# A change to a kernel

A Trainium2 kernel in raw Bass. Each change is traced through the code before it is run; then its result is given, and at the end why.

## The inputs

The reference program's inputs, by name, type and shape:

~~~text
x: float32 [4, 1024, 256]
ctx_1024: float32 [4, 77, 256]
L0_xattn_Wq: float32 [256, 1024]
L0_xattn_bq: float32 [1024]
L0_xattn_Wk: float32 [256, 1024]
L0_xattn_bk: float32 [1024]
L0_xattn_Wv: float32 [256, 1024]
L0_xattn_bv: float32 [1024]
L0_xattn_Wo: float32 [1024, 256]
L0_xattn_bo: float32 [256]
L0_xattn_gamma: float32 [256]
L0_xattn_beta: float32 [256]
L0_ffn_Wg: float32 [256, 32]
L0_ffn_W1: float32 [32, 256, 128]
L0_ffn_W2: float32 [32, 128, 256]
L0_ffn_W3: float32 [32, 256, 128]
L0_ffn_Ws1: float32 [256, 256]
L0_ffn_Ws2: float32 [256, 256]
L0_ffn_Ws3: float32 [256, 256]
~~~

## The kernel

This version passes the check below. Parts that the changes do not touch are left out, as marked.

~~~python
import itertools
from contextlib import ExitStack
import concourse.bass as bass
from concourse import mybir
F32 = mybir.dt.float32
BF16 = mybir.dt.bfloat16
U8 = mybir.dt.uint8
I32 = mybir.dt.int32
U32 = mybir.dt.uint32
ALU = mybir.AluOpType
ACT = mybir.ActivationFunctionType
AX = mybir.AxisListType.X
P = 128
BANK = 512
RSQRT_SEED = 0x5F3759DF
NEWTON = 3
RSQRT_OPS = 3 + 3 * NEWTON
def attention_moe_kernel(nc, x, ctx, Wq, bq, Wk, bk, Wv, bv, Wo, bo, gamma, beta,
                         Wg, W1, W2, W3, Ws1, Ws2, Ws3, out):
    B, S, D = x.shape
    SK = ctx.shape[1]
    HD = Wq.shape[1]
    DH = 64
    NH = HD // DH
    E, _, H = W1.shape
    HS = Ws1.shape[1]
    TOPK = 4
    EPS_LN, EPS_ATT = 1e-5, 1e-3
    T = B * S
    KC = D // P
    HP = HD // P
    HK = NH * SK
    CK = (HK + P - 1) // P
    HKP = CK * P
    BK = B * SK
    HB = BANK // SK
    SB = -(-NH // HB)
    TG = 4
    GT = TG * P
    NT = T // P
    NG = NT // TG
    CAP = 4 * T * TOPK // E
    REG = CAP + P
    DUMMY = E * REG
# ... lines 45 to 57 left out
    EW = 3 * D
    EARLY = 5
# ... lines 60 to 63 left out
    xt = x.rearrange("b s d -> (b s) d")
# ... lines 65 to 69 left out
    with ExitStack() as stack:
        def sb(name, shape, dt=F32, scope=stack):
            return scope.enter_context(nc.sbuf_tensor(name, shape, dt))
        def sem(name):
            return stack.enter_context(nc.semaphore(name))
        big = sb("big", [P, E * EW])
        ew = big[:, :].rearrange("p (e n) -> p e n", e=E)
        a_at = EARLY * EW
        AVO = KC * HK + CK * D
        avo = big[:, a_at:a_at + B * AVO].rearrange("p (b n) -> p b n", b=B)
        A = avo[:, :, 0:KC * HK].rearrange("p b (k n) -> p k b n", k=KC)
# ... lines 81 to 87 stand in the diff
        onesb = sb("onesb", [P, P], BF16)
        iota_e = sb("iota_e", [P, E])
# ... lines 90 to 95 left out
        ln1 = sb("ln1", [P, NT, 2])
        ln1g = sb("ln1g", [P, 2, TG, 2])
# ... lines 98 to 100 left out
        gamma_b = sb("gamma_b", [P, D])
        beta_b = sb("beta_b", [P, D])
        zero = sb("zero", [P, D])
        filler = sb("filler", [P, ROW])
        dummy_rows = sb("dummy_rows", [P, ROW])
# ... lines 106 to 111 stand in the diff
        wk_sb = sb("wk_sb", [P, KC, HD], scope=p0)
        wv_sb = sb("wv_sb", [P, KC, HD], scope=p0)
        wo_sb = sb("wo_sb", [P, HP, D], scope=p0)
        NB = 3 * HP + KC
        bias_rows = sb("bias_rows", [NB, P], scope=p0)
# ... lines 117 to 120 left out
        wq_shift = sb("wq_shift", [P, HP], scope=p0)
        wqT = sb("wqT", [P, HP, D], scope=p0)
        kT = sb("kT", [P, HP, BK], scope=p0)
        vT = sb("vT", [P, HP, BK], scope=p0)
# ... lines 125 to 131 stand in the diff
        sm = sb("sm", [P, 2, HKP])
        pT = sb("pT", [P, 2, CK, P])
        as_k = "p t d -> p (t d)"
        xg_mid = [early[:, i, :, :].rearrange(as_k).rearrange("p (k n) -> p k n", k=KC) for i in range(2)]
# ... lines 136 to 143 left out
        upto = sb("upto", [P, E, E])
# ... lines 145 to 152 left out
        xnT = sb("xnT", [P, 2, KC, P], scope=p1)
        nmax = sb("nmax", [P, 2, NH], scope=p1)
        ssum = sb("ssum", [P, 2, NH], scope=p1)
        sinv = sb("sinv", [P, 2, NH], scope=p1)
# ... lines 157 to 198 left out
        base = sb("base", [P, NT, D])
# ... lines 200 to 212 left out
        def bank(i, n=1):
            return psum[:, i * BANK:(i + n) * BANK]
        scores_ps, pt_ps, o_ps, m_ps = bank(0, 3), bank(3, 3), bank(6), bank(7)
        def head_scores(h0, h1):
            at = h0 // HB * BANK + h0 % HB * SK
            return scores_ps[:, at:at + (h1 - h0) * SK]
        s = {n: sem(n) for n in """consts_raw consts upto_raw upto_ready
            ld_ctx ld_bias ld_wq ld_wk ld_wv ld_wo ld_bc ld_small ld_xs weights ld_base zeroed filled dummy_filled
            p0_psum p0_act p0_dve bo_h_ready bq_ready voT_padded wq_shift_ready wq_shifted
            ln1_stats ln1_aggr ln1_step ln1_ready ln1g_ready pad_ready
            xn_ready xt_psum xnT_sbuf scores_psum nmax_ready exped inverted probs_ready
            pt_psum pT_sbuf out_psum res_ready res_stats mv2_ready scaled_ready ln2_step xb_ready x2_ready
# ... lines 225 to 227 left out
            slot_e_ready picked_ready slotf_ready slot_ready pairs_e_ready rows_of_y_ready pair_ready weights_ready
            count_psum tab_step fill_ready tab_psum tab_ready
            s_psum s_silu s_gated z_psum z_added
            xbT_psum xbT_sbuf eh_psum eg_ready eh_ready ehT_psum ehT_sbuf yrow_ready eo_psum eo_ready
            ysum_step""".split()}
        ld_xin = [sem(f"ld_xin{t}") for t in range(TG)]
        ld_xres = [sem(f"ld_xres{p}") for p in range(2)]
        lists_ready = [sem(f"lists_ready{p}") for p in range(2)]
        x2_stored = [sem(f"x2_stored{p}") for p in range(2)]
        ld_xg = [sem(f"ld_xg{p}") for p in range(2)]
        ld_x = [sem(f"ld_xblk{i}") for i in range(NX)]
        scattered = [sem(f"scattered{i}") for i in range(NX)]
        ld_x2g = [sem(f"ld_x2g{p}") for p in range(2)]
        base_stored = [sem(f"base_stored{p}") for p in range(2)]
        ld_xg_end = sem("ld_xg_end")
        ld_y = [sem(f"ld_y{p}") for p in range(RING)]
        stored = [sem(f"stored{p}") for p in range(RING)]
        def wait(eng, name, n):
            if not isinstance(n, int) or n > 0:
                eng.wait_ge(s[name] if isinstance(name, str) else name, n)
# ... lines 248 to 263 left out
        def num(j, p, t=None):
            return j * 2 + p if t is None else j * (2 * TG) + (p * TG + t)
        def wrap(n, size):
            return n % size
        def phase1(eng, step, first=1):
# ... lines 269 to 292 left out
        def packed_table(eng, name, row, n):
            assert n // PACK % 2 == 0
            regs = [eng.alloc_register(f"{name}{k}") for k in range(2)]
            def load_turn(i):
                values = {0: eng.snap(regs[0], min_val=0, max_val=2 ** 31 - 1)} if not isinstance(i, int) or i else {}
                def of_block(q):
                    w, byte = (q + PACK) // PACK, (q + PACK) % PACK
                    if w not in values:
                        eng.reg_load([regs[w % 2]], tabp[row:row + 1, bass.ds(i * (n // PACK) + w, 1)])
                        values[w] = eng.snap(regs[w % 2], min_val=0, max_val=2 ** 31 - 1)
# ... lines 303 to 310 stand in the diff
        products += [("a", d, 2 * j + i) for j in range(HP) for d in range(KC) for i in range(2)]
        for d in range(KC):
# ... lines 313 to 322 stand in the diff
                last = max((moved_by[e].index(q) for q in qs if mover[q] == e), default=None)
# ... lines 324 to 330 stand in the diff
            eng.wait_ge(s["p0_dve"], len(moved_by["dve"]))
        def phase1_over(eng):
# ... lines 333 to 337 left out
            eng.wait_ge(s["xnT_sbuf"], NT + 1)
        SP_FILLS, ACT_FILLS = 21, 26
        def fill_lists(eng, parts):
            regs = [eng.alloc_register(f"fill{parts[0][0]}_{k}") for k in range(max(e1 - e0 for e0, e1 in parts))]
            for e0, e1 in parts:
                eng.reg_load(regs[:e1 - e0], fill_at[0:1, e0:e1])
                for r in regs[:e1 - e0]:
                    at = eng.snap(r, min_val=0, max_val=DUMMY - P)
                    eng.dma_start(lists[bass.ds(at, P), :].rearrange("(a b) n -> a (b n)", a=16),
                                  lists[FILLER:FILLER + P, :].rearrange("(a b) n -> a (b n)", a=16)
                                  ).then_inc(s["filled"], 16)
# ... lines 349 to 355 left out
            return 4 if g < MID else 4 + 2 * (g % 2)
# ... lines 357 to 387 stand in the diff
                        at = (2 * k + i) * H
# ... lines 389 to 401 stand in the diff
                    load_x(jn, pn, t)
                if live(j, p):
                    sp.dma_start(y_d[bass.ds(num(j, p, t) * GT, GT), :].rearrange("(p r) d -> p r d", p=P),
                                 zero[:, :].unsqueeze(1).to_broadcast([P, TG, D])).then_inc(s["zeroed"], 16)
# ... lines 406 to 472 left out
            def load_turn(i):
# ... lines 474 to 477 left out
                for q in range(NX):
                    at = sp.snap(first_row[q], min_val=0, max_val=DUMMY)
# ... lines 480 to 519 left out
        def _(pool):
# ... lines 521 to 537 left out
            for rows_sb, at in ((filler, YPAIRS), (dummy_rows, YPAIRS + E * P)):
                pool.iota(rows_sb[:, Y_AT:W_AT], [[P, E]], base=at, channel_multiplier=1, **kw).then_inc(s["consts_raw"], 1)
            pool.affine_select(out=ident[:, :], in_=ident[:, :], compare_op=ALU.not_equal, fill=1.0, base=0,
                               pattern=[[-1, P]], channel_multiplier=1).then_inc(s["consts_raw"], 1)
            pool.affine_select(out=before[:, :], in_=before[:, :], compare_op=ALU.is_gt, fill=0.0, base=0,
# ... lines 543 to 554 stand in the diff
                    tt, k = i // TOPK, i % TOPK
                    pool.indirect_dma_start(
# ... lines 557 to 562 stand in the diff
                    wait(pool, "rows_of_y_ready", num(jh, ph) + 1)
# ... lines 564 to 566 left out
                if live(j, p):
                    wait(pool, "inverted", num(j, p, t) + 1)
                    e3 = sm[:, t % 2, 0:HK].rearrange("p (h k) -> p h k", h=NH)
                    pool.tensor_tensor(e3, e3, sinv[:, t % 2, :].unsqueeze(2).to_broadcast([P, NH, SK]), ALU.mult
                                       ).then_inc(s["probs_ready"], 1)
# ... lines 572 to 594 left out
        def p0_copy(eng, dst, src, bias=None):
# ... lines 596 to 602 left out
        def p0_move(e, q):
            src, kind = p0_bank(q), q[0]
            if kind == "bias":
                return p0_copy(e, biasT[:, :], src[:, 0:NB])
            if kind == "ctx":
                return p0_copy(e, ctxT[:, :, q[1] * SK:(q[1] + 1) * SK],
                               src[:, 0:KC * SK].rearrange("p (k n) -> p k n", k=KC))
            if kind == "wq":
                return nc.scalar.activation(wqT[:, q[1], :], src[:, 0:D], ACT.Copy, accum_out=wq_sum[:, q[1]:q[1] + 1])
            if kind == "k":
                return p0_copy(e, kT[:, q[1], :], src[:, 0:BK], biasT[:, HP + q[1]:HP + q[1] + 1])
            if kind == "v":
                return p0_copy(e, vT[:, q[1], :], src[:, 0:BK], biasT[:, 2 * HP + q[1]:2 * HP + q[1] + 1])
            if kind == "a":
                return p0_copy(e, A[:, q[1], :, q[2] * SK:(q[2] + 1) * SK],
                               src[:, 0:BK].rearrange("p (b n) -> p b n", b=B))
            if kind == "vo":
                return p0_copy(e, voT[:, :, q[2] * SK:(q[2] + 1) * SK],
                               src[:, 0:BK].rearrange("p (b n) -> p b n", b=B), bo_h[:, q[1]:q[1] + 1])
            if kind == "voT":
                _, d, b, c = q
                n = min(4, CK - c)
                return p0_copy(e, VO[:, b, c:c + n, d * P:(d + 1) * P],
                               src[:, 0:n * P].rearrange("p (c n) -> p c n", c=n))
# ... lines 627 to 639 stand in the diff
                wait(act, ld_xin[t], (num(j, p) + 1) * 16)
                nc.scalar.activation(xn[:, t, :], xin[:, t, :], ACT.Identity, scale=ln1g[:, p, t, 0:1],
                                     bias=ln1g[:, p, t, 1:2]).then_inc(s["xn_ready"], 1)
            def move_xnT(j, p, t):
                wait(act, "scores_psum", (num(j, p, t) - 1) * SB)
                wait(act, "xt_psum", num(j, p, t) + 1)
                nc.scalar.activation(xnT[:, t % 2, :, :].rearrange("p k n -> p (k n)"), pt_ps[:, HKP:HKP + D], ACT.Copy
                                     ).then_inc(s["xnT_sbuf"], 1)
            def move_xn2T(jh, ph, half, ps=m_ps):
                g = num(jh, ph)
                wait(act, "xn2T_stored", g * 16)
# ... lines 651 to 661 stand in the diff
                wait(act, "prefix_psum", g + 1)
# ... lines 663 to 673 left out
            def make_rows(jr, pr, tiles):
                for tt in tiles:
                    wait(act, lists_ready[pr], jr * (16 * TG * TOPK))
                    wait(act, "nmr3_ready", num(jr, pr) + 1)
# ... lines 678 to 688 stand in the diff
                                                bias=nmax[:, t % 2, h:h + 1], accum_out=ssum[:, t % 2, h:h + 1])
                    if h % HB == HB - 1 or h == NH - 1:
                        last.then_inc(s["exped"], 1)
            def move_pT(j, p, t):
                m = num(j, p, t)
                for c in range(0, CK, 4):
                    wait(act, "out_psum", m - 1)
                    wait(act, "pt_psum", m * 3 + (c // 4 + 1))
# ... lines 697 to 703 stand in the diff
                jx, px, tx = tile_ago(j, p, t, -2)
# ... lines 705 to 771 left out
        def rsqrt(dve, name, base, var, eps, w):
            def after(i):
                dve.wait_ge(s[name], base + i)
            nc.vector.tensor_scalar(w[:, 0, :], var, eps, None, ALU.add).then_inc(s[name], 1)
            after(1)
            nc.vector.tensor_scalar(w[:, 1, :].bitcast(I32), w[:, 0, :].bitcast(I32), 1, None, ALU.logical_shift_right
                                    ).then_inc(s[name], 1)
            after(2)
            nc.vector.tensor_scalar(w[:, 2, :].bitcast(I32), w[:, 1, :].bitcast(I32), -1.0, float(RSQRT_SEED),
                                    ALU.mult, ALU.add).then_inc(s[name], 1)
            for k in range(NEWTON):
                after(3 + 3 * k)
                nc.vector.tensor_tensor(w[:, 3, :], w[:, 2, :], w[:, 2, :], ALU.mult).then_inc(s[name], 1)
                after(4 + 3 * k)
                nc.vector.scalar_tensor_tensor(w[:, 1, :], w[:, 3, :], -0.5, w[:, 0, :], ALU.mult, ALU.mult
                                               ).then_inc(s[name], 1)
                after(5 + 3 * k)
                nc.vector.scalar_tensor_tensor(w[:, 2, :], w[:, 1, :], 1.5, w[:, 2, :], ALU.add, ALU.mult
                                               ).then_inc(s[name], 1)
        @block.vector
        def _(dve):
# ... lines 793 to 799 stand in the diff
            def shift_wq():
                dve.wait_ge(s["p0_act"], moved_by["act"].index(("wq", HP - 1)) + 1)
                dve.wait_ge(s["bq_ready"], 1)
                nc.vector.scalar_tensor_tensor(wq_shift[:, :], wq_sum[:, :], -1.0 / D, bq_d[:, :], ALU.mult, ALU.add
                                               ).then_inc(s["wq_shift_ready"], 1)
                dve.wait_ge(s["wq_shift_ready"], 1)
                for j in range(HP):
# ... lines 807 to 820 stand in the diff
                        p0_moved(dve, ("bias",))
# ... lines 822 to 849 stand in the diff
            tops_due = counter(dve, "top_ready", 3 * TG, TG)
# ... lines 851 to 855 left out
            def second_center(jh, ph):
                g = num(jh, ph)
                for t in range(TG):
                    wait(dve, "mv2_ready", g * TG + (t + 1))
                    wait(dve, "x2_ready", (g - 1) * TG + (t + 1))
                    nc.vector.scalar_tensor_tensor(scaled[:, t, :], res[:, t, :], mv2[:, t, 0:1], gamma_b[:, :],
                                                   ALU.subtract, ALU.mult).then_inc(s["scaled_ready"], 1)
# ... lines 863 to 955 left out
            def place(jh, ph):
# ... lines 957 to 971 left out
                nc.vector.tensor_reduce(slotf[:, :, :], picked[:, :, :, :], AX, ALU.add).then_inc(s["slotf_ready"], 1)
                wait(dve, "slotf_ready", g + 1)
                nc.vector.tensor_scalar(slot[:, ph, :, :], slotf[:, :, :], trash_p[:, 0:1], None, ALU.add
# ... lines 975 to 994 stand in the diff
                if t == 1 and live(*ago(j, p, -1)) and live(j, p):
                    group_ln1(*ago(j, p, -1))
# ... lines 997 to 1007 left out
                jm, pm, tm = tile_ago(j, p, t, 2)
                if live(jm, pm):
# ... lines 1010 to 1015 left out
                    nc.vector.bn_stats(st2[:, tm, :], res[:, tm, :]).then_inc(s["res_stats"], 1)
                if t == 0 and live(*g2):
                    g = num(*g2)
                    wait(dve, "xn2T_stored", g * 16)
                    wait(dve, "xn2T_psum", g * 2 + 2)
# ... lines 1021 to 1029 stand in the diff
                    third_norm(*g1)
            phase1(dve, step, 2)
            drain(step, 0, 1)
            def shared_gate(g, c):
# ... lines 1034 to 1036 left out
                nc.vector.tensor_tensor(sh_out[:, c, :], sg_in[:, c, :], bank(2 + c), ALU.mult).then_inc(s["s_gated"], 1)
            def add_shared(g):
                wait(dve, ld_x2g[g % 2], 32 if g != 1 else 16)
                for half in range(2):
                    wait(dve, "z_psum", g * 2 + (half + 1))
                    to = x2g[g][:, 2 * half:2 * half + 2, :].rearrange("p t d -> p (t d)")
                    nc.vector.tensor_tensor(to, to, bank(4 + half), ALU.add).then_inc(s["z_added"], 1)
# ... lines 1044 to 1089 left out
            expert, first, at, row, row1, past_end, turn_e, turned = (tabw[:, i, :] for i in range(8))
# ... lines 1091 to 1125 left out
            def sum_group(g):
# ... lines 1127 to 1130 left out
                so_far, done = terms[0], sums_upto[g] - len(terms) + 1
# ... lines 1132 to 1166 left out
        def _(pe):
            mm = nc.tensor.matmul
            def transpose(out, in_):
                n = in_.shape[0]
                return nc.tensor.transpose(out, in_, ident[0:n, 0:n])
            def product(q):
                ps, kind = p0_bank(q), q[0]
                if kind == "bias":
                    pe.wait_ge(s["ld_bias"], 64)
                    return transpose(ps[:, 0:NB], bias_rows[:, :])
                if kind == "ctx":
                    pe.wait_ge(s["ld_ctx"], 16)
# ... lines 1179 to 1181 left out
                if kind == "wq":
                    pe.wait_ge(s["ld_wq"], 16)
                    for k in range(KC):
                        last = transpose(ps[:, k * P:(k + 1) * P], wq_sb[:, k, q[1] * P:(q[1] + 1) * P])
# ... lines 1186 to 1192 stand in the diff
                                  stop=k == KC - 1)
                    return last
                if kind == "a":
                    _, d, h = q
                    half = slice(h % 2 * DH, (h % 2 + 1) * DH)
# ... lines 1198 to 1201 left out
                if kind == "vo":
                    _, d, h = q
                    half = slice(h % 2 * DH, (h % 2 + 1) * DH)
                    pe.wait_ge(s["ld_wo"], 16)
# ... lines 1206 to 1210 left out
                p0_moved(pe, *[("vo", d, h) for h in range(NH)])
# ... lines 1212 to 1233 stand in the diff
                        last = transpose(ps[:, (k * 2 + tt) * P:(k * 2 + tt + 1) * P],
                                         rows[:, pr, half * 2 + tt, k * P:(k + 1) * P])
                last.then_inc(s["xn2T_psum"], 1)
            def make_logits(tt):
                for k in range(KC):
                    last = mm(m_ps[:, tt * E:(tt + 1) * E], xn2T[:, k, tt * P:(tt + 1) * P], wg[:, k, :],
                              start=k == 0, stop=k == KC - 1)
# ... lines 1241 to 1257 stand in the diff
                    wait(pe, "earlier_ready", num(j2, p2))
# ... lines 1259 to 1271 left out
                jm, pm, tm = tile_ago(j, p, t, 1)
                jn, pn, tn = tile_ago(j, p, t, -1)
                if live(jn, pn) and live(j, p):
                    wait(pe, "pT_sbuf", (n - 1) * 3)
                    transpose_x(jn, pn, tn).then_inc(s["xt_psum"], 1)
                jo, po, to = tile_ago(j, p, t, 2)
                if live(jo, po):
                    m = num(jo, po, to)
                    wait(pe, "res_ready", m)
                    for c in range(CK):
                        if c % 4 == 0:
                            wait(pe, "pT_sbuf", m * 3 + (c // 4 + 1))
                        last = mm(o_ps[:, 0:D], pT[:, to % 2, c, :], VO[:, bass.ds(batch(jo, po), 1), c, :],
                                  start=c == 0, stop=c == CK - 1)
                    last.then_inc(s["out_psum"], 1)
                if t == 0 and live(j2, p2):
                    wait(pe, "xn2T_sbuf", num(j2, p2) * 2 + 1)
# ... lines 1289 to 1302 stand in the diff
                        last = make_logits(tt)
# ... lines 1304 to 1306 left out
            pe.wait_ge(s["exped"], NT * SB)
            pe.wait_ge(s["pT_sbuf"], NT * 3)
            pe.wait_ge(s["xnT_sbuf"], NT + 1)
# ... lines 1310 to 1419 left out
def kernel(**inputs):
# ... lines 1421 to 1430 left out
    shape = inputs["x"].shape
# ... lines 1432 to 1435 left out
~~~

## The check

Each version is built for the chip and then run in the instruction-level simulator with its race detector on. The run must end, and the outputs must be finite and agree with the reference within bounds. A version can fail by a data race, a semaphore race, a deadlock, NaN or inf, wrong values, a read of memory that it has not written, or a refusal by the build. The simulator fills memory that was never written with NaN and refuses most reads of bytes that still belong to an earlier tile.

## Change 1, to the kernel above

~~~diff
--- before.py
+++ after.py
@@ -81,7 +81,7 @@
         VO = avo[:, :, KC * HK:AVO].rearrange("p b (c n) -> p b c n", c=CK)
         MIDDLE = (a_at + (B - 1) * AVO) // EW
         wq_sb = big[:, 0:KC * HD].rearrange("p (k n) -> p k n", k=KC)
-        xs = big[:, KC * HD:KC * HD + TG * D].rearrange("p (t d) -> p t d", t=TG)
+        xs = [big[:, KC * HD:KC * HD + TG * D].rearrange("p (t d) -> p t d", t=TG)]
         assert KC * HD + TG * D <= a_at and a_at + B * AVO <= E * EW
         ident = sb("ident", [P, P])
         before = sb("before", [P, P], BF16)
@@ -106,6 +106,8 @@
         pair = sb("pair", [P, TG, TOPK])
         before_sum = sb("before_sum", [P, 2, E], BF16)
         early = sb("early", [P, 3, TG, D])
+        xs += [early[:, i, :, :] for i in range(3)]
+        NXS = len(xs)
         p0 = ExitStack()
         ctx_sb = sb("ctx_sb", [SK, B, D], scope=p0)
         ctxT = sb("ctxT", [P, KC, BK], scope=p0)
@@ -125,7 +127,7 @@
         voT = sb("voT", [P, B, HKP], scope=p0)
         st1 = sb("st1", [P, NT, 6], scope=p0)
         mv1 = sb("mv1", [P, NT, 2], scope=p0)
-        nw1 = sb("nw1", [P, 4, NT], scope=p0)
+        nw1 = sb("nw1", [P, 2, 4, NT // 2], scope=p0)
         p0.close()
         xin = sb("xin", [P, TG, D])
         xn = sb("xn", [P, TG, D])
@@ -303,8 +305,8 @@
                     return ((values[w] >> (8 * byte)) & (E - 1)).with_bounds(min_val=0, max_val=E - 1)
                 return of_block
             return load_turn
-        products = [("bias",)]
-        products += [("ctx", b) for b in range(B)]
+        products = [("ctx", b) for b in range(B)]
+        products += [("bias",)]
         products += [("k", j) for j in range(HP)]
         products += [("wq", j) for j in range(HP)]
         products += [("v", j) for j in range(HP)]
@@ -313,10 +315,22 @@
             products += [("vo", d, h) for h in range(NH)]
             products += [("voT", d, b, c) for b in range(B) for c in range(0, CK, 4)]
         number = {q: i for i, q in enumerate(products)}
-        mover = {q: "dve" if i % 2 else "act" for i, q in enumerate(products)}
-        norm_at = ("vo", 1, 1)
-        mover.update({("vo", 1, h): "act" for h in range(2, 8)})
+        mover = {q: "act" if i % 2 else "dve" for i, q in enumerate(products)}
         mover.update({("wq", j): "act" for j in range(HP)})
+        firsts = [("vo", 0, 0), ("voT", 0, 0, 0), ("vo", 1, 0), ("voT", 1, 0, 0)]
+        begins = [number[q] for q in firsts] + [len(products)]
+        for part in (1, 3):
+            for i, q in enumerate(products[begins[part]:begins[part + 1]]):
+                mover[q] = "act" if i % 3 == 0 else "dve"
+        banks = {q: number[q] % 8 for q in products[:begins[0]]}
+        for i, q in enumerate(products[begins[0]:begins[1]]):
+            banks[q] = (3, 4, 6, 7, 0, 1, 2)[i % 7] if i < 7 else (3, 4, 6, 7)[(i - 7) % 4]
+        for i, q in enumerate(products[begins[1]:]):
+            banks[q] = (3, 4, 6, 7)[(i + 1) % 4]
+        held, bank_of = {}, {}
+        for q in products:
+            held[q] = bank_of.get(banks[q])
+            bank_of[banks[q]] = q
         moved_by = {e: [q for q in products if mover[q] == e] for e in ("act", "dve")}
         def p0_moved(eng, *qs):
             for e in ("act", "dve"):
@@ -324,7 +338,7 @@
                 if last is not None:
                     eng.wait_ge(s["p0_" + e], last + 1)
         def p0_bank(q):
-            return bank(number[q] % 8)
+            return bank(banks[q])
         def phase0_over(eng):
             eng.wait_ge(s["ln1_ready"], 1)
             eng.wait_ge(s["p0_act"], len(moved_by["act"]))
@@ -357,31 +371,38 @@
         block = stack.enter_context(nc.Block())
         @block.sync
         def _(sp):
+            def load_w(w_sb, w, name):
+                sp.dma_start(w_sb, w.rearrange("(k p) n -> p k n", p=P)).then_inc(s[name], 16)
+            def load_xs(g):
+                if g >= NXS:
+                    sp.wait_ge(s["ln1_stats"], (g - NXS + 1) * TG)
+                sp.dma_start(xs[g % NXS], xt[g * GT:(g + 1) * GT, :].rearrange("(t p) d -> p t d", p=P)
+                             ).then_inc(s["ld_xs"], 16)
             sp.dma_start(ctx_sb[:, :, :], ctx.rearrange("b k d -> k b d")).then_inc(s["ld_ctx"], 16)
-            for i, v in enumerate((bq, bk, bv, bo)):
-                n = v.shape[0] // P
-                sp.dma_start(bias_rows[i * HP:i * HP + n, :], v.rearrange("(c p) -> c p", p=P)
-                             ).then_inc(s["ld_bias"], 16)
-            for w_sb, w, name in ((wk_sb[:, :, :], Wk, "ld_wk"), (wq_sb, Wq, "ld_wq"), (wv_sb[:, :, :], Wv, "ld_wv")):
-                sp.dma_start(w_sb, w.rearrange("(k p) n -> p k n", p=P)).then_inc(s[name], 16)
+            for half in range(2):
+                cols = slice(half * HD // 2, (half + 1) * HD // 2)
+                load_w(wk_sb[:, :, cols], Wk[:, cols], "ld_wk")
+            load_xs(0)
+            load_xs(1)
+            load_w(wq_sb, Wq, "ld_wq")
+            load_xs(2)
+            load_w(wv_sb[:, :, :], Wv, "ld_wv")
+            load_xs(3)
             sp.dma_start(wo_sb[:, :, :], Wo.rearrange("(c p) n -> p c n", p=P)).then_inc(s["ld_wo"], 16)
-            for t_sb, v in ((gamma_b, gamma), (beta_b, beta)):
-                sp.dma_start(t_sb[:, :], v.partition_broadcast(P)).then_inc(s["ld_bc"], 16)
-            for g in range(NG):
-                if g:
-                    sp.wait_ge(s["ln1_stats"], g * TG)
-                sp.dma_start(xs, xt[g * GT:(g + 1) * GT, :].rearrange("(t p) d -> p t d", p=P)
-                             ).then_inc(s["ld_xs"], 16)
+            def load_x(j, p, t):
+                sp.dma_start(xin[:, t, :], xt[bass.ds(wrap(num(j, p, t), NT) * P, P), :]).then_inc(ld_xin[t], 16)
+            sp.wait_ge(s["p0_psum"], number[("ctx", B - 1)] + 1)
+            for t in range(TG):
+                load_x(0, 0, t)
+            for g in range(NXS, NG):
+                load_xs(g)
             sp.dma_start(wg[:, :, :], Wg.rearrange("(k p) n -> p k n", p=P)).then_inc(s["ld_small"], 16)
             for i, w in enumerate((Ws1, Ws3)):
                 sp.dma_start(ws13[:, :, i * HS:(i + 1) * HS], w.rearrange("(k p) n -> p k n", p=P)
                              ).then_inc(s["ld_small"], 16)
             sp.dma_start(ws2[:, :, :], Ws2.rearrange("(k p) n -> p k n", p=P)).then_inc(s["ld_small"], 16)
-            def load_x(j, p, t):
-                sp.dma_start(xin[:, t, :], xt[bass.ds(wrap(num(j, p, t), NT) * P, P), :]).then_inc(ld_xin[t], 16)
-            sp.wait_ge(s["p0_psum"], number[("ctx", B - 1)] + 1)
-            for t in range(TG):
-                load_x(0, 0, t)
+            for t_sb, v in ((gamma_b, gamma), (beta_b, beta)):
+                sp.dma_start(t_sb[:, :], v.partition_broadcast(P)).then_inc(s["ld_bc"], 16)
             def load_experts(e0, e1, name):
                 for k in range(KC):
                     for i, w in enumerate((W1, W3)):
@@ -389,13 +410,15 @@
                         sp.dma_start(ew[:, e0:e1, at:at + H], w[e0:e1, k * P:(k + 1) * P, :].rearrange("e p n -> p e n")
                                      ).then_inc(s[name], 16)
                 sp.dma_start(ew[:, e0:e1, 2 * D:3 * D], W2[e0:e1].rearrange("e p n -> p e n")).then_inc(s[name], 16)
-            sp.wait_ge(s["ln1_ready"], 1)
-            load_experts(0, EARLY, "weights")
             sp.wait_ge(s["consts"], 1)
             sp.dma_start(lists[DUMMY:DUMMY + P, :], dummy_rows[:, :]).then_inc(s["dummy_filled"], 16)
             sp.dma_start(lists[FILLER:FILLER + P, :], filler[:, :]).then_inc(s["dummy_filled"], 16)
-            phase0_over(sp)
             def step(j, p, t):
+                if isinstance(j, int) and num(j, p, t) == 2:
+                    phase0_over(sp)
+                if isinstance(j, int) and num(j, p, t) == TG:
+                    sp.wait_ge(s["ln1_ready"], 2)
+                    load_experts(0, EARLY, "weights")
                 jn, pn = ago(j, p, -1)
                 if live(j, p):
                     wait(sp, "xn_ready", num(j, p, t) + 1)
@@ -543,12 +566,13 @@
                                pattern=[[1, P]], channel_multiplier=-1).then_inc(s["consts_raw"], 1)
             pool.wait_ge(s["consts_raw"], len(raw) + 4)
             pool.memset(zero[:, :], 0.0).then_inc(s["consts"], 1)
-            phase0_over(pool)
-            pool.memset(upto[:, :, :], 1.0).then_inc(s["upto_raw"], 1)
-            pool.wait_ge(s["upto_raw"], 1)
-            pool.affine_select(out=upto[:, :, :], in_=upto[:, :, :], compare_op=ALU.is_ge, fill=0.0, base=0,
-                               pattern=[[1, E], [-1, E]], channel_multiplier=0).then_inc(s["upto_ready"], 1)
-            pool.wait_ge(s["ld_bc"], 32)
+            def mark_upto():
+                phase0_over(pool)
+                pool.memset(upto[:, :, :], 1.0).then_inc(s["upto_raw"], 1)
+                pool.wait_ge(s["upto_raw"], 1)
+                pool.affine_select(out=upto[:, :, :], in_=upto[:, :, :], compare_op=ALU.is_ge, fill=0.0, base=0,
+                                   pattern=[[1, E], [-1, E]], channel_multiplier=0).then_inc(s["upto_ready"], 1)
+                pool.wait_ge(s["ld_bc"], 32)
             slots_due = counter(pool, "slot_ready", 2, 1)
             def scatter_rows(jh, ph, first, last):
                 for i in range(first, last):
@@ -557,6 +581,8 @@
                         out=lists, out_offset=bass.IndirectOffsetOnAxis(ap=slot[:, ph, tt, k:k + 1], axis=0),
                         in_=rows[:, ph, tt, :], in_offset=None).then_inc(lists_ready[ph], 16)
             def step(j, p, t):
+                if isinstance(j, int) and num(j, p, t) == TG:
+                    mark_upto()
                 jh, ph = ago(j, p, 3)
                 if t == 0 and live(jh, ph):
                     wait(pool, "rows_ready", (num(jh, ph) + 1) * TG)
@@ -627,13 +653,10 @@
             raise AssertionError(q)
         @block.scalar
         def _(act):
-            for q in moved_by["act"]:
-                act.wait_ge(s["p0_psum"], number[q] + 1)
-                if q[0] in ("k", "v"):
-                    p0_moved(act, ("bias",))
-                if q[0] == "vo":
-                    act.wait_ge(s["bo_h_ready"], 1)
-                p0_move("act", q).then_inc(s["p0_act"], 1)
+            for i, v in enumerate((bq, bk, bv, bo)):
+                n = v.shape[0] // P
+                act.dma_start(bias_rows[i * HP:i * HP + n, :], v.rearrange("(c p) -> c p", p=P)
+                              ).then_inc(s["ld_bias"], 16)
             def norm_x(j, p, t):
                 wait(act, "ln1g_ready", num(j, p) + 1)
                 wait(act, "res_ready", num(j, p, t) + (1 - TG))
@@ -651,11 +674,6 @@
                 wait(act, "xn2T_psum", g * 2 + (half + 1))
                 nc.scalar.activation(xn2T[:, :, half * 2 * P:(half + 1) * 2 * P],
                                      ps.rearrange("p (k n) -> p k n", k=KC), ACT.Copy).then_inc(s["xn2T_sbuf"], 1)
-            act.wait_ge(s["p0_psum"], number[("v", HP - 1)] + 1)
-            norm_x(0, 0, 0)
-            norm_x(0, 0, 1)
-            phase0_over(act)
-            move_xnT(0, 0, 0)
             def take_pos(jr, pr):
                 g = num(jr, pr)
                 wait(act, "slot_e_ready", g)
@@ -678,11 +696,11 @@
                     nc.scalar.activation(rows[:, pr, tt, 0:D], x2[:, pr, tt, :], ACT.Identity,
                                          scale=nw3[:, 2, tt:tt + 1], bias=nmr3[:, tt:tt + 1]
                                          ).then_inc(s["rows_ready"], 1)
-            def exp_scores(j, p, t):
+            def exp_scores(j, p, t, first=0, last_h=NH):
                 n = num(j, p, t)
                 wait(act, "inverted", n - 1)
                 wait(act, "pt_psum", (n - 1) * 3)
-                for h in range(NH):
+                for h in range(first, last_h):
                     if h % HB == 0:
                         wait(act, "nmax_ready", n * 2 + (1 if h < 2 * HB else 2))
                     last = nc.scalar.activation(sm[:, t % 2, h * SK:(h + 1) * SK], head_scores(h, h + 1), ACT.Exp,
@@ -697,7 +715,36 @@
                     k = min(4, CK - c)
                     nc.scalar.activation(pT[:, t % 2, c:c + k, :].rearrange("p c n -> p (c n)"),
                                          pt_ps[:, c * P:(c + k) * P], ACT.Copy).then_inc(s["pT_sbuf"], 1)
+            norm_at, first_xT_at = [q for q in moved_by["act"] if q[0] == "a"][12], [q for q in moved_by["act"] if q[:2] == ("vo", 0)][1]
+            exps_at = [[q for q in moved_by["act"] if q[:2] == ("voT", d)][1:] for d in range(KC)]
+            more_at = [q for q in moved_by["act"] if q[:2] == ("vo", 1)][2]
+            assert [len(e) for e in exps_at] == [SB, SB]
+            for q in moved_by["act"]:
+                act.wait_ge(s["p0_psum"], number[q] + 1)
+                if q[0] in ("k", "v"):
+                    p0_moved(act, ("bias",))
+                if q[0] == "vo":
+                    act.wait_ge(s["bo_h_ready"], 1)
+                p0_move("act", q).then_inc(s["p0_act"], 1)
+                if q == norm_at:
+                    norm_x(0, 0, 0)
+                    norm_x(0, 0, 1)
+                if q == first_xT_at:
+                    move_xnT(0, 0, 0)
+                for t, at in enumerate(exps_at):
+                    if q in at:
+                        c = at.index(q)
+                        if c == 0:
+                            move_xnT(0, 0, t + 1)
+                        exp_scores(0, 0, t, c * HB, min((c + 1) * HB, NH))
+                if q == more_at:
+                    norm_x(0, 0, 2)
+            move_pT(0, 0, 0)
+            norm_x(0, 0, 3)
+            phase0_over(act)
             def step(j, p, t):
+                if isinstance(j, int) and 0 <= num(j, p, t) < 2:
+                    return
                 g1, g2 = ago(j, p, 1), ago(j, p, 2)
                 jn, pn, tn = tile_ago(j, p, t, -1)
                 jm, pm, tm = tile_ago(j, p, t, 1)
@@ -793,7 +840,7 @@
             def stats1(g):
                 dve.wait_ge(s["ld_xs"], 16 * (g + 1))
                 for t in range(g * TG, (g + 1) * TG):
-                    nc.vector.bn_stats(st1[:, t, :], xs[:, t % TG, :]).then_inc(s["ln1_stats"], 1)
+                    nc.vector.bn_stats(st1[:, t, :], xs[g % NXS][:, t % TG, :]).then_inc(s["ln1_stats"], 1)
                 for t in range(g * TG, (g + 1) * TG):
                     dve.wait_ge(s["ln1_stats"], t + 1)
                     nc.vector.bn_aggr(mv1[:, t, :], st1[:, t, :]).then_inc(s["ln1_aggr"], 1)
@@ -807,14 +854,55 @@
                     nc.vector.tensor_scalar(wqT[:, j, :], wqT[:, j, :], wq_shift[:, j:j + 1], None, ALU.add
                                             ).then_inc(s["wq_shifted"], 1)
             nc.vector.memset(voT[:, :, HK:HKP], 0.0).then_inc(s["voT_padded"], 1)
-            stats_at = [("v", 0), ("v", 5), ("a", 1, 1), ("a", 1, 6), ("a", 1, 11), ("vo", 0, 0), ("vo", 0, 10), ("voT", 0, 3, 4)]
+            def norm1(half):
+                n0 = half * NT // 2
+                mean, var = mv1[:, n0:n0 + NT // 2, 0], mv1[:, n0:n0 + NT // 2, 1]
+                of_half, w = ln1[:, n0:n0 + NT // 2, :], nw1[:, half, :, :]
+                done = half * (RSQRT_OPS + 2)
+                dve.wait_ge(s["ln1_aggr"], n0 + NT // 2)
+                rsqrt(dve, "ln1_step", done, var, EPS_LN, w)
+                dve.wait_ge(s["ln1_step"], done + RSQRT_OPS)
+                nc.vector.tensor_copy(of_half[:, :, 0], w[:, 2, :]).then_inc(s["ln1_step"], 1)
+                dve.wait_ge(s["ln1_step"], done + RSQRT_OPS + 1)
+                nc.vector.scalar_tensor_tensor(w[:, 3, :], mean, -1.0, w[:, 2, :], ALU.mult, ALU.mult
+                                               ).then_inc(s["ln1_step"], 1)
+                dve.wait_ge(s["ln1_step"], done + RSQRT_OPS + 2)
+                nc.vector.tensor_scalar(of_half[:, :, 1], w[:, 3, :], 1.0, None, ALU.add).then_inc(s["ln1_ready"], 1)
+            def group_ln1(j, p):
+                wait(dve, "xn_ready", (num(j, p) - 1) * TG)
+                if isinstance(j, int) and num(j, p) >= NG // 2:
+                    wait(dve, "ln1_ready", 2)
+                nc.vector.tensor_scalar(ln1g[:, p, :, :], ln1[:, bass.ds(wrap(num(j, p), NG) * TG, TG), :], 1.0, None, ALU.mult
+                                        ).then_inc(s["ln1g_ready"], 1)
+            def maxima(j, p, t):
+                n = num(j, p, t)
+                wait(dve, "exped", (n - 1) * SB)
+                for i, (h0, h1) in enumerate(((0, 2 * HB), (2 * HB, NH))):
+                    wait(dve, "scores_psum", n * SB + 2 + i)
+                    sc = (scores_ps[:, 0:2 * BANK].rearrange("p (b n) -> p b n", b=2)[:, :, 0:HB * SK]
+                          .rearrange("p b (h k) -> p b h k", h=HB) if i == 0 else
+                          head_scores(h0, h1).rearrange("p (h k) -> p h k", h=h1 - h0))
+                    mx = nmax[:, t % 2, h0:h1]
+                    nc.vector.tensor_reduce(mx.rearrange("p (b h) -> p b h", b=2) if i == 0 else mx, sc, AX, ALU.max,
+                                            negate=True).then_inc(s["nmax_ready"], 1)
+            def invert(j, p, t):
+                n = num(j, p, t)
+                wait(dve, "probs_ready", n - 1)
+                wait(dve, "exped", (n + 1) * SB)
+                nc.vector.reciprocal(sinv[:, t % 2, :], ssum[:, t % 2, :]).then_inc(s["inverted"], 1)
+            stats_at = [("k", 1), ("k", 3), ("k", 5), ("wq", 0)]
+            invert_at = [q for q in moved_by["dve"] if q[:2] == ("vo", 1)][-2]
             for q in products:
-                if q[0] == "ctx" and q[1] == B - 1:
+                if q == ("k", 1):
                     p0_moved(dve, ("bias",))
                     nc.vector.tensor_scalar(bq_d[:, :], biasT[:, 0:HP], 1.0 / D, None, ALU.mult
                                             ).then_inc(s["bq_ready"], 1)
                     nc.vector.tensor_scalar(bo_h[:, :], biasT[:, 3 * HP:NB], 1.0 / NH, None, ALU.mult
                                             ).then_inc(s["bo_h_ready"], 1)
+                if q == firsts[1]:
+                    maxima(0, 0, 0)
+                if q == firsts[3]:
+                    maxima(0, 0, 1)
                 if mover[q] == "dve":
                     dve.wait_ge(s["p0_psum"], number[q] + 1)
                     if q[0] in ("k", "v"):
@@ -822,28 +910,21 @@
                     if q[0] == "vo":
                         dve.wait_ge(s["bo_h_ready"], 1)
                     p0_move("dve", q).then_inc(s["p0_dve"], 1)
+                if q == invert_at:
+                    invert(0, 0, 0)
+                if q in stats_at:
+                    stats1(stats_at.index(q))
                 if q == ("v", 3):
                     shift_wq()
-                if q in stats_at:
-                    stats1(stats_at.index(q))
-                if q == norm_at:
-                    dve.wait_ge(s["ln1_aggr"], NT)
-                    rsqrt(dve, "ln1_step", 0, mv1[:, :, 1], EPS_LN, nw1)
-                    dve.wait_ge(s["ln1_step"], RSQRT_OPS)
-                    nc.vector.tensor_copy(ln1[:, :, 0], nw1[:, 2, :]).then_inc(s["ln1_step"], 1)
-                    dve.wait_ge(s["ln1_step"], RSQRT_OPS + 1)
-                    nc.vector.scalar_tensor_tensor(nw1[:, 3, :], mv1[:, :, 0], -1.0, nw1[:, 2, :], ALU.mult, ALU.mult
-                                                   ).then_inc(s["ln1_step"], 1)
-                    dve.wait_ge(s["ln1_step"], RSQRT_OPS + 2)
-                    nc.vector.tensor_scalar(ln1[:, :, 1], nw1[:, 3, :], 1.0, None, ALU.add).then_inc(s["ln1_ready"], 1)
-            def group_ln1(j, p):
-                wait(dve, "xn_ready", (num(j, p) - 1) * TG)
-                nc.vector.tensor_scalar(ln1g[:, p, :, :], ln1[:, bass.ds(wrap(num(j, p), NG) * TG, TG), :], 1.0, None, ALU.mult
-                                        ).then_inc(s["ln1g_ready"], 1)
-            dve.wait_ge(s["ln1_ready"], 1)
-            group_ln1(0, 0)
+                if q == ("wq", 1):
+                    norm1(0)
+                    group_ln1(0, 0)
+                if q == ("v", HP - 1):
+                    dve.wait_ge(s["p0_psum"], number[q] + 1)
+                    nc.vector.memset(sm[:, :, HK:HKP], 0.0).then_inc(s["pad_ready"], 1)
+            group_ln1(0, 1)
+            invert(0, 0, 1)
             phase0_over(dve)
-            nc.vector.memset(sm[:, :, HK:HKP], 0.0).then_inc(s["pad_ready"], 1)
             res_stats_due = counter(dve, "res_stats", 4 * TG, TG)
             x2_stats_due = counter(dve, "x2_stats", 4 * TG, TG)
             probs_due = counter(dve, "prob_ready", 3, 1)
@@ -975,20 +1056,18 @@
                                         ).then_inc(s["slot_ready"], 1)
             def step(j, p, t):
                 n = num(j, p, t)
-                heads = "p (h k) -> p h k"
                 g1, g2, g3 = (ago(j, p, d) for d in (1, 2, 3))
+                if isinstance(j, int) and 0 <= n < 2:
+                    return
                 if t == 1 and live(*g2):
                     shift_logits(*g2)
                 if live(j, p):
-                    wait(dve, "exped", (n - 1) * SB)
-                    for i, (h0, h1) in enumerate(((0, 2 * HB), (2 * HB, NH))):
-                        wait(dve, "scores_psum", n * SB + 2 + i)
-                        sc = (scores_ps[:, 0:2 * BANK].rearrange("p (b n) -> p b n", b=2)[:, :, 0:HB * SK]
-                              .rearrange("p b (h k) -> p b h k", h=HB) if i == 0 else
-                              head_scores(h0, h1).rearrange(heads, h=h1 - h0))
-                        mx = nmax[:, t % 2, h0:h1]
-                        nc.vector.tensor_reduce(mx.rearrange("p (b h) -> p b h", b=2) if i == 0 else mx, sc, AX, ALU.max,
-                                                negate=True).then_inc(s["nmax_ready"], 1)
+                    maxima(j, p, t)
+                if isinstance(j, int) and num(j, p) == 0:
+                    stats1(NXS + 2 * (t - 2))
+                    stats1(NXS + 2 * (t - 2) + 1)
+                if isinstance(j, int) and n == TG:
+                    norm1(1)
                 if t == 0 and live(*g3):
                     label_rows(*g3)
                     place(*g3)
@@ -1021,9 +1100,7 @@
                     nc.vector.tensor_copy(xn2T[:, :, 2 * P:4 * P], m_ps.rearrange("p (k n) -> p k n", k=KC)
                                           ).then_inc(s["xn2T_sbuf"], 1)
                 if live(j, p):
-                    wait(dve, "probs_ready", n - 1)
-                    wait(dve, "exped", (n + 1) * SB)
-                    nc.vector.reciprocal(sinv[:, t % 2, :], ssum[:, t % 2, :]).then_inc(s["inverted"], 1)
+                    invert(j, p, t)
                 if t == 1 and live(*g1):
                     second_norm(*g1)
                 if t == 2 and live(*g1):
@@ -1186,7 +1263,7 @@
                     return last
                 if kind in "kv":
                     w_sb = wk_sb if kind == "k" else wv_sb
-                    pe.wait_ge(s["ld_w" + kind], 16)
+                    pe.wait_ge(s["ld_w" + kind], 32 if kind == "k" and q[1] >= HP // 2 else 16)
                     p0_moved(pe, *[("ctx", b) for b in range(B)])
                     for k in range(KC):
                         last = mm(ps[:, 0:BK], w_sb[:, k, q[1] * P:(q[1] + 1) * P], ctxT[:, k, :], start=k == 0,
@@ -1212,22 +1289,53 @@
                 for i in range(min(4, CK - c)):
                     last = transpose(ps[:, i * P:(i + 1) * P], voT[:, b, (c + i) * P:(c + i + 1) * P])
                 return last
-            pe.wait_ge(s["consts"], 1)
-            for i, q in enumerate(products):
-                if i >= 8:
-                    p0_moved(pe, products[i - 8])
-                product(q).then_inc(s["p0_psum"], 1)
-            phase0_over(pe)
-            pe.wait_ge(s["pad_ready"], 1)
-            pe.wait_ge(s["ld_small"], 64)
             def transpose_x(j, p, t):
                 wait(pe, "xn_ready", num(j, p, t) + 1)
                 for k in range(KC):
                     last = transpose(pt_ps[:, HKP + k * P:HKP + (k + 1) * P], xn[:, t, k * P:(k + 1) * P])
                 return last
-            transpose_x(0, 0, 0).then_inc(s["xt_psum"], 1)
             def batch(j, p):
                 return j
+            def make_scores(j, p, t):
+                n, b = num(j, p, t), batch(j, p)
+                wait(pe, "xnT_sbuf", n + 1)
+                for c in range(SB):
+                    h0, h1 = c * HB, min((c + 1) * HB, NH)
+                    cols = slice(h0 * SK, h1 * SK)
+                    wait(pe, "exped", (n - 1) * SB + (c + 1))
+                    for k in range(KC):
+                        last = mm(head_scores(h0, h1), xnT[:, t % 2, k, :], A[:, k, bass.ds(b, 1), cols],
+                                  start=k == 0, stop=k == KC - 1)
+                    last.then_inc(s["scores_psum"], 1)
+            def transpose_probs(j, p, t):
+                m = num(j, p, t)
+                wait(pe, "pT_sbuf", m * 3)
+                wait(pe, "xnT_sbuf", min(m + 3, NT + 1) if isinstance(m, int) else m + 3)
+                wait(pe, "probs_ready", m + 1)
+                for c in range(CK):
+                    last = transpose(pt_ps[:, c * P:(c + 1) * P], sm[:, t % 2, c * P:(c + 1) * P])
+                    if c % 4 == 3 or c == CK - 1:
+                        last.then_inc(s["pt_psum"], 1)
+            pe.wait_ge(s["consts"], 1)
+            for q in products:
+                if q == firsts[0]:
+                    p0_moved(pe, *[r for r in products[:begins[0]] if banks[r] == 5])
+                    transpose_x(0, 0, 0).then_inc(s["xt_psum"], 1)
+                if q == firsts[1]:
+                    p0_moved(pe, *[r for r in products[:begins[1]] if r[0] == "a" or banks[r] < SB])
+                    make_scores(0, 0, 0)
+                    transpose_x(0, 0, 1).then_inc(s["xt_psum"], 1)
+                if q == firsts[3]:
+                    make_scores(0, 0, 1)
+                    wait(pe, "xnT_sbuf", 2)
+                    transpose_x(0, 0, 2).then_inc(s["xt_psum"], 1)
+                if held[q] is not None:
+                    p0_moved(pe, held[q])
+                product(q).then_inc(s["p0_psum"], 1)
+            phase0_over(pe)
+            pe.wait_ge(s["pad_ready"], 1)
+            pe.wait_ge(s["ld_small"], 64)
+            transpose_probs(0, 0, 0)
             def transpose_rows(jr, pr, half, ps=m_ps):
                 for tt in range(2):
                     for k in range(KC):
@@ -1241,17 +1349,10 @@
                 return last
             def step(j, p, t):
                 n = num(j, p, t)
-                b = batch(j, p)
+                if isinstance(j, int) and 0 <= n < 2:
+                    return
                 if live(j, p):
-                    wait(pe, "xnT_sbuf", n + 1)
-                    for c in range(SB):
-                        h0, h1 = c * HB, min((c + 1) * HB, NH)
-                        cols = slice(h0 * SK, h1 * SK)
-                        wait(pe, "exped", (n - 1) * SB + (c + 1))
-                        for k in range(KC):
-                            last = mm(head_scores(h0, h1), xnT[:, t % 2, k, :], A[:, k, bass.ds(b, 1), cols],
-                                      start=k == 0, stop=k == KC - 1)
-                        last.then_inc(s["scores_psum"], 1)
+                    make_scores(j, p, t)
                 jh, ph = ago(j, p, 1)
                 j2, p2 = ago(j, p, 2)
                 if t == 2 and live(j2, p2):
@@ -1289,14 +1390,7 @@
                     wait(pe, "rows_ready", num(j2, p2) * TG + 4)
                     transpose_rows(j2, p2, 1)
                 if live(jm, pm):
-                    m = num(jm, pm, tm)
-                    wait(pe, "pT_sbuf", m * 3)
-                    wait(pe, "xnT_sbuf", min(m + 3, NT + 1) if isinstance(m, int) else m + 3)
-                    wait(pe, "probs_ready", m + 1)
-                    for c in range(CK):
-                        last = transpose(pt_ps[:, c * P:(c + 1) * P], sm[:, tm % 2, c * P:(c + 1) * P])
-                        if c % 4 == 3 or c == CK - 1:
-                            last.then_inc(s["pt_psum"], 1)
+                    transpose_probs(jm, pm, tm)
                 if t == 0 and live(j2, p2):
                     wait(pe, "xn2T_sbuf", num(j2, p2) * 2 + 2)
                     for tt in range(TG):
~~~

### Trace

1. Hunks in order.
 - `xs` becomes a list: one slot in `big` plus three `early` slots, with `NXS = 4`. `nw1` is split into two halves.
 - `products` puts ctx before bias. `mover`, `banks` and `held` are new.
 - SP: `Wk` goes in two halves on `ld_wk`. `load_xs` calls on `ld_xs` are interleaved with the weights. `xin` loads, `phase0_over` and `load_experts` move.
 - Pool: `mark_upto` moves to tile 4. ACT: issues the bias DMAs and does tiles 0 and 1 inside phase 0.
 - DVE: `norm1(half)`, `maxima`, `invert`, an earlier pad memset, and `stats1` of groups 4 to 7 inside the steps.
 - PE: the `ld_wk` wait becomes 16 or 32. `make_scores` and `transpose_probs` are hoisted, and steps 0 and 1 return early.

2. Sizes: `("vo", 0, 10)`, `("v", 5)` and `("a", 1, 11)` fit HP = 8 and NH = 16, and d reaches 1, so KC = 2 and D = 256. Eight old `stats_at` entries give NG = 8 and NT = 32. The assertion `[SB, SB]` and three increments per `move_pT` fit SB = 3.

3. PSUM in phase 0. `transpose_x(0,0,0)` writes `pt_ps` from column HKP. With CK of 9 or 10 this lies inside bank 5. Before it, PE waits for all earlier products of bank 5 to be moved, and later products use only 3, 4, 6, 7, or 0, 1, 2 for the first vo items. Before `make_scores(0,0,0)` PE waits on `r[0] == "a" or banks[r] < SB`, which covers banks 0 to 2. The second `transpose_x` follows `xnT_sbuf` 1 inside `make_scores`; the third follows an explicit `wait(pe, "xnT_sbuf", 2)`. The remaining products wait for `held[q]`. No collision is found here.

4. Could the hoisted tiles wait in a cycle? PE at `firsts[1]` needs `xnT_sbuf` 1. ACT produces it after its second `("vo",0,·)` move, and that product is already issued. DVE runs `maxima(0,0,0)` before its voT moves, and PE has issued those scores by then. ACT's first exponential needs `nmax_ready` 1, then 2. At `firsts[3]` PE needs `exped` 1 to 3, given during voT d = 0 by three ACT moves. `transpose_x(0,0,2)` needs `xn_ready` 3, given by `more_at` in vo d = 1. `move_xnT(0,0,2)` waits `scores_psum` 3 and `xt_psum` 3, both met. `invert(0,0,0)` needs `exped` 3. `move_pT(0,0,0)` needs `pt_psum`, which follows PE's `phase0_over`; that needs only moves ACT has already made. There is no cycle.

5. Are steps 0 and 1 fully replaced? Tiles 0 and 1 have scores, maxima, exponentials and inverts; x tiles 1 and 2 are transposed; `norm_x` covers 0 to 3; `transpose_probs(0,0,0)` and `move_pT(0,0,0)` match step 1. At n = 2 PE waits `xnT_sbuf` 3 and `exped` 4 to 6, which `exps_at[1]` supplies. The counts agree.

6. Reuse of p0 memory. `xin` starts where `ctx_sb` was and is loaded after `p0_psum` passes the last ctx. `xn` is written only after a product of kind a, so k and v products have finished with `ctxT` and `wk_sb`. The pad memset of `sm` waits for the last v product. `pT` is first written after PE's `phase0_over`. The places of `xnT` and of what covers `st1`, `mv1` and `nw1` depend on omitted lines; nothing is concluded there.

7. Groups 4 to 7 of `xs`. `load_xs(4)` waits `ln1_stats` 4 and `load_xs(7)` waits 16, so each slot is refilled after its `bn_stats`. `stats1` at t = 2 and 3 takes groups 4, 5 and 6, 7. `norm1(1)` at n = 4 waits `ln1_aggr` 32 and continues `ln1_step` at RSQRT_OPS + 2, which is what the first half leaves. Expert loads into `big` wait `ln1_ready` 2. These closures concern reuse; the arrival of the loads is separate.

8. Does `ld_xs` identify a group? Formerly there was one slot, and each load waited `sp.wait_ge(s["ln1_stats"], g * TG)`, so at most one increment of 16 was pending. That wait now applies only where `g >= NXS`. Groups 0, 1, 2 and 3 are issued by SP with no wait among them, all with `.then_inc(s["ld_xs"], 16)`. DVE's `stats1(0)` waits 16, `stats1(1)` 32, and so on. SP issues `load_xs(0)` and `load_xs(1)` back to back.

9. Could the shared SP queue give the order? The Trainium skill's DMA page says completion is not FIFO per issuing engine: each DMA is spread over engines that finish independently. It describes exactly two in-flight DMAs sharing a semaphore, where a wait for the first 16 passes on increments of the second. For example, 12 engines of group 0 and 4 of group 1 give 16 while part of `xs[0]` has not landed. So the wait of 16 can be met by different increments, and `bn_stats` of group 0 is not ordered after its load.

10. The same test on `ld_wk`. The two halves are issued consecutively by `load_w(wk_sb[:, :, cols], Wk[:, cols], "ld_wk")`, each adding 16. PE waits `32 if kind == "k" and q[1] >= HP // 2 else 16`, so for j = 0, 1, 2, 3 the wait is 16 with 32 coming. No wait lies between the issues. This is the same fault, on columns 0 to 511 of `wk_sb`. By contrast `ld_bias` waits for its total of 64, `ld_small` 64 and `ld_bc` 32, which are safe, and the printed in-flight slots such as `ld_xin` have one semaphore each.

11. Weighing. The partial waits on `ld_wk` and `ld_xs` are present on every schedule, early in phase 0, and the race detector is likely to name the semaphore before any stale value matters. The underlying data race is the same defect seen through memory, so C ranks above B. The omitted overlays are a lesser uncertainty, and a detector that treats one queue as ordered would let the version through. The forecast is a semaphore race, first at the `ld_wk` wait of 16 or the `ld_xs` wait of 16.

Verdict before the run: it fails with a semaphore race (chance of passing: 20 in 100).

### Result

The version failed with a semaphore race.

~~~text
SemaphoreRace: PE (I-6476) waits for semaphore $107 ld_wk >= 16, which can be met by SP (I-53) (incremented it to 16) and also by SP (I-54) (incremented it to 32): on hardware the wait may pass after either.
~~~

## Trying a fix

Steps 8 to 10 found this fault. The message's `ld_wk` >= 16 is PE's wait for the first half; I-53 and I-54 are the two `load_w` halves of `Wk`, which raise it to 16 and 32. The `ld_xs` waits of `stats1` have the same slip. Each load in flight needs its own semaphore.

~~~diff
--- before.py
+++ after.py
@@ -220,5 +220,5 @@
             return scores_ps[:, at:at + (h1 - h0) * SK]
         s = {n: sem(n) for n in """consts_raw consts upto_raw upto_ready
-            ld_ctx ld_bias ld_wq ld_wk ld_wv ld_wo ld_bc ld_small ld_xs weights ld_base zeroed filled dummy_filled
+            ld_ctx ld_bias ld_wq ld_wk ld_wk1 ld_wv ld_wo ld_bc ld_small ld_xs weights ld_base zeroed filled dummy_filled
             p0_psum p0_act p0_dve bo_h_ready bq_ready voT_padded wq_shift_ready wq_shifted
             ln1_stats ln1_aggr ln1_step ln1_ready ln1g_ready pad_ready
@@ -233,4 +233,5 @@
             xbT_psum xbT_sbuf eh_psum eg_ready eh_ready ehT_psum ehT_sbuf yrow_ready eo_psum eo_ready
             ysum_step""".split()}
+        ld_xs = [s["ld_xs"]] + [sem(f"ld_xs{i}") for i in range(1, NXS)]
         ld_xin = [sem(f"ld_xin{t}") for t in range(TG)]
         ld_xres = [sem(f"ld_xres{p}") for p in range(2)]
@@ -378,9 +379,9 @@
                     sp.wait_ge(s["ln1_stats"], (g - NXS + 1) * TG)
                 sp.dma_start(xs[g % NXS], xt[g * GT:(g + 1) * GT, :].rearrange("(t p) d -> p t d", p=P)
-                             ).then_inc(s["ld_xs"], 16)
+                             ).then_inc(ld_xs[g % NXS], 16)
             sp.dma_start(ctx_sb[:, :, :], ctx.rearrange("b k d -> k b d")).then_inc(s["ld_ctx"], 16)
             for half in range(2):
                 cols = slice(half * HD // 2, (half + 1) * HD // 2)
-                load_w(wk_sb[:, :, cols], Wk[:, cols], "ld_wk")
+                load_w(wk_sb[:, :, cols], Wk[:, cols], ("ld_wk", "ld_wk1")[half])
             load_xs(0)
             load_xs(1)
@@ -839,5 +840,5 @@
         def _(dve):
             def stats1(g):
-                dve.wait_ge(s["ld_xs"], 16 * (g + 1))
+                dve.wait_ge(ld_xs[g % NXS], 16 * (g // NXS + 1))
                 for t in range(g * TG, (g + 1) * TG):
                     nc.vector.bn_stats(st1[:, t, :], xs[g % NXS][:, t % TG, :]).then_inc(s["ln1_stats"], 1)
@@ -1264,5 +1265,5 @@
                 if kind in "kv":
                     w_sb = wk_sb if kind == "k" else wv_sb
-                    pe.wait_ge(s["ld_w" + kind], 32 if kind == "k" and q[1] >= HP // 2 else 16)
+                    pe.wait_ge(s["ld_wk1" if kind == "k" and q[1] >= HP // 2 else "ld_w" + kind], 16)
                     p0_moved(pe, *[("ctx", b) for b in range(B)])
                     for k in range(KC):
~~~

Each half of `Wk` and each slot of `xs` now has its own count. Group g + 4 shares a semaphore with group g, but SP issues it after an `ln1_stats` count that follows DVE's wait for group g, so its increment is ordered after that wait. Four more semaphores are needed, and the total rests partly on lines left out. Reuse of `st1`, `mv1` and `nw1` during steps 2 to 4 could still hide a second fault. Passing is somewhat more likely than not. Chance of passing: 62 in 100.

The patched version failed with a data race.

~~~text
RaceCondition: Single-core race (core 0)
READ(ln1) without proper synchronization with prior op WRITE(ln1) which is DVE instruction #57, but this READ is only synchronized with DVE instructions through #56.
Prior Instruction I-4383 : DVE TensorScalarPtr wait:S[ln1_step]>=14 out=[dt.float32@ln1_set+1:[[64, 128], [2, 16]]] in=[dt.float32@nw1_set+48:[[128, 128], [1, 16]], 1] op0=AluOpType.add reverse0=False op1=AluOpType.bypass reverse1=False apply_transpose=False is_tensor_scalar_addr=False is_scalar_tensor_tensor=False is_tensor_tensor_scan=False negate_second_output=False  update:S[ln1_ready]++1
[cut]
~~~

### A second try, on top of the first

The semaphore race is gone, and a fault that it hid now shows. I-4383 waits for `ln1_step` >= 14, which is `RSQRT_OPS` + 2 = 12 + 2. It writes every second element of `ln1` from offset 1, so it is the last instruction of `norm1(0)`. It alone raises `ln1_ready` to 1. The reader's own line is cut, but `group_ln1(0, 0)` follows at once and reads `ln1`. That helper waits for `ln1_ready` only from group NG // 2 on. DVE is therefore synchronized through #56, the write counted by 14, and not with #57. Change 1 dropped `dve.wait_ge(s["ln1_ready"], 1)` before this call. The wait belongs between `norm1(0)` and the call; it also covers the later `group_ln1(0, 1)`.

~~~diff
--- before.py
+++ after.py
@@ -920,4 +920,5 @@
                 if q == ("wq", 1):
                     norm1(0)
+                    dve.wait_ge(s["ln1_ready"], 1)
                     group_ln1(0, 0)
                 if q == ("v", HP - 1):
~~~

The wait restores the order that the version before change 1 had. It cannot deadlock, because DVE has already issued the instruction that gives the count. Groups 4 to 7 keep their wait for 2 wherever `j` is an integer; whether the first such call is unrolled rests on lines left out. The remaining risk is a further hidden fault, likely in the overlays of `st1`, `mv1` and `nw1` or in the early `sm` memset. Passing is a little more likely than not. Chance of passing: 64 in 100.

The patched version passed the check.

The pass confirms that the added wait closes the race on `ln1`; the patched version was not run on a chip. Together the patches cure both faults and keep the split of `Wk` and the slots of `xs`, at the price of four semaphores. The `ld_xs` hunks were not tested alone. The first cause's "Each load in flight needs its own semaphore" is too wide: `ld_bias` takes four loads and is waited for at its total, 64. The doubts about overlays and an unrolled call were guesses at left-out lines.

## Why change 1 failed

For the loads, the deciding rule is on the Trainium skill's DMA page: a DMA's 16 is a sum of increments from engines that finish independently. Before the change `Wk` was one DMA, and every load of `xs` after the first waited for `ln1_stats`.

For `ln1`, the Trainium skill's VectorE page gives the rule: the pipeline flush between two Vector instructions does not make a read after a write safe, so the reader needs a wait that covers the write, or an explicit drain. The removed wait stood there for that.

A chip can be harmed: those two pages report stale reads on trn2 both from two in-flight DMAs that share a semaphore and from consecutive Vector instructions with no wait between them, in the forms measured. This kernel on a chip: not run.

The trace in hindsight. The forecast was right. Step 10 decided it, with step 9 supplying the rule; the result settles step 11's doubt whether the detector treats one queue as ordered, and names `ld_wk`, not `ld_xs`. The `ld_xs` fault of step 8 was never reported by a run, but it follows from the same rule and the patched version lacks it.

Step 4, "that needs only moves ACT has already made", is false: the printed `phase0_over` also waits for `ln1_ready` 1 and, through `p0_dve`, for the moves by DVE. No cycle follows. Step 1 calls `mover` new, which is false: the kernel before the change has it, and the change rewrites it.

The trace missed the second fault: no step lists the removed `dve.wait_ge(s["ln1_ready"], 1)`, and the first try's forecast looked for a hidden fault in overlays instead. The second run showed it. Step 6 rested partly on left-out lines and said so.

To carry over. When a change splits a load or lets several loads run ahead, check every wait below the total on a semaphore that more than one in-flight DMA increments; issue order on SP does not tell which DMA filled the count. When it moves code, list each wait that it removes and find what now orders the read behind it, also on the same engine.
